# A change to a kernel

A Trainium2 kernel in raw Bass. Each change is traced through the code before it is run; then its result is given, and at the end why.

## The inputs

The reference program's inputs, by name, type and shape:

~~~text
x: float32 [2, 2048, 512]
ctx_1024: float32 [2, 77, 512]
L0_attn_W_in: float32 [1552, 512]
L0_attn_conv_w: float32 [1536, 4]
L0_attn_conv_b: float32 [1536]
L0_attn_A_param: float32 [16]
L0_attn_dt_bias: float32 [16]
L0_attn_W_out: float32 [512, 512]
L0_xattn_q_w: float32 [512, 512]
L0_xattn_q_b: float32 [512]
L0_xattn_k_w: float32 [512, 512]
L0_xattn_k_b: float32 [512]
L0_xattn_v_w: float32 [512, 512]
L0_xattn_v_b: float32 [512]
L0_xattn_o_w: float32 [512, 512]
L0_xattn_o_b: float32 [512]
L0_ffn_slot_query: float32 [1, 16, 512]
L0_ffn_d_Wq: float32 [512, 512]
L0_ffn_d_Wk: float32 [512, 512]
L0_ffn_d_Wv: float32 [512, 512]
L0_ffn_d_Wo: float32 [512, 512]
L0_ffn_d_bq: float32 [512]
L0_ffn_d_bk: float32 [512]
L0_ffn_d_bv: float32 [512]
L0_ffn_d_bo: float32 [512]
L0_ffn_c_Wq: float32 [512, 512]
L0_ffn_c_Wk: float32 [512, 512]
L0_ffn_c_Wv: float32 [512, 512]
L0_ffn_c_Wo: float32 [512, 512]
L0_ffn_c_bq: float32 [512]
L0_ffn_c_bk: float32 [512]
L0_ffn_c_bv: float32 [512]
L0_ffn_c_bo: float32 [512]
L0_ffn_e_ln_g: float32 [16, 512]
L0_ffn_e_ln_b: float32 [16, 512]
L0_ffn_e_W1: float32 [16, 512, 2048]
L0_ffn_e_b1: float32 [16, 2048]
L0_ffn_e_Wg: float32 [16, 512, 2048]
L0_ffn_e_bg: float32 [16, 2048]
L0_ffn_e_W2: float32 [16, 2048, 512]
L0_ffn_e_b2: float32 [16, 512]
~~~

## The kernel

This version passes the check below. Parts that the changes do not touch are left out, as marked.

~~~python
from contextlib import ExitStack
import concourse.bass as bass
import concourse.mybir as mybir
F32 = mybir.dt.float32
ALU = mybir.AluOpType
ACT = mybir.ActivationFunctionType
AX = mybir.AxisListType
P = 128
BATCH, SEQ, D = 2, 2048, 512
TOKENS = BATCH * SEQ
TILES = TOKENS // P
CHUNKS = SEQ // P
KC = D // P
HEADS = 16
HD = D // HEADS
HG = P // HD
GROUPS = HEADS // HG
# ... lines 18 to 37 left out
PAIRS = ((8, 9), (10, 11), (0, 1), (2, 3), (4, 5), (6, 7))
NP = len(PAIRS)
NX = 2
NCB = NP - NX
# ... lines 42 to 48 left out
class Stage:
    def __init__(self, nc, tag, arena=None, room=0, lends=False):
        self.nc, self.tag, self.stack, self.arena, self.room, self.used, self.taken, self.lends = nc, tag, ExitStack(), arena, room, 0, [], lends
    def __enter__(self):
        return self
    def __exit__(self, *a):
# ... lines 55 to 57 left out
        return self.stack.__exit__(*a)
    def sb(self, name, shape):
# ... lines 60 to 66 left out
        return self.stack.enter_context(self.nc.sbuf_tensor(f"{self.tag}_{name}", shape, F32))
    def banks(self, n=8):
        return [self.stack.enter_context(self.nc.psum_tensor(f"{self.tag}_bank{i}", [P, 512], F32)) for i in range(n)]
# ... lines 70 to 103 left out
def cb_pairs(q):
    return NCB * (q // NP) + max(0, q % NP - NX + 1)
def x_pairs(q):
    return NX * (q // NP) + min(q % NP + 1, NX)
def project_pair(nc, pe, hold, q, bank):
    s, b = hold["mix"], q // NP
    if q % NP == 0:
        pe.wait_ge(hold["xT_in"][b % 2], 16 * (b // 2 + 1))
    wait_later(pe, s["proj_out"], q - 1)
    for i, m in enumerate(PAIRS[q % NP]):
        for k in range(KC):
            last = nc.tensor.matmul(bank[:, i * BT:(i + 1) * BT], hold["win"][:, k, m * P:(m + 1) * P],
                                    hold["xT"][b % 2][:, k, :], start=(k == 0), stop=(k == KC - 1))
    last.then_inc(s["proj_done"], 1)
def take_pair(nc, act, hold, q, bank):
    s, b, taps, convb = hold["mix"], q // NP, hold["taps"], hold["convb"]
    m0 = PAIRS[q % NP][0]
    proj, conv = hold["proj"][b % 2], hold["conv"][b % 2]
    act.wait_ge(s["proj_done"], q + 1)
    if q >= 2 * NP:
        act.wait_ge(s["convCB"], cb_pairs(q - 2 * NP))
        act.wait_ge(s["y_done"], 2 * (b - 2) + 2)
    if b:
        act.wait_ge(s["proj_out"], q - NP + 1)
        nc.scalar.activation(proj[:, m0:m0 + 2, 0:HALO], hold["proj"][(b - 1) % 2][:, m0:m0 + 2, BT:BT + HALO], ACT.Copy).then_inc(s["halo_done"], 1)
    nc.scalar.activation(proj[:, m0:m0 + 2, HALO:], bank[:].rearrange("p (m t) -> p m t", m=2), ACT.Copy).then_inc(s["halo_done"], 1)
# ... lines 130 to 132 left out
def halo_steps(q):
    return q + 1 + max(0, q + 1 - NP)
def weigh_taps(nc, act, hold, q):
    s, b, taps = hold["mix"], q // NP, hold["taps"]
    m0, n = PAIRS[q % NP][0], x_pairs(q)
    proj, product = hold["proj"][b % 2], hold["product"][(n - 1) % 2]
# ... lines 139 to 142 left out
    for k in range(HALO):
        for i in range(2):
            last = nc.scalar.activation(product[:, k, i, :], proj[:, m0 + i, k:k + BT], ACT.Copy, scale=taps[:, m0 + i, k:k + 1])
    last.then_inc(s["prod_done"], 1)
def add_taps(nc, pool, hold, q):
    s, b = hold["mix"], q // NP
    m0, n = PAIRS[q % NP][0], x_pairs(q)
    conv, product = hold["conv"][b % 2][:, m0:m0 + 2, :], hold["product"][(n - 1) % 2]
    pool.wait_ge(s["proj_out"], q + 1)
    pool.wait_ge(s["prod_done"], n)
    for k in range(HALO):
        if k:
            pool.wait_ge(s["convX_step"], 2 * (n - 1) + k)
        last = nc.gpsimd.tensor_tensor(conv, conv, product[:, k, :, :], ALU.add)
        last.then_inc(s["convX_step"] if k < HALO - 1 else s["convX"], 1)
def convolve(nc, dve, hold, q):
    s, b, taps = hold["mix"], q // NP, hold["taps"]
    m0, n = PAIRS[q % NP][0], cb_pairs(q)
    proj, conv = hold["proj"][b % 2], hold["conv"][b % 2]
    dve.wait_ge(s["proj_out"], q + 1)
    dve.wait_ge(s["halo_done"], halo_steps(q))
    if b == 0:
        dve.wait_ge(s["halo_zeros"], 1)
    for k in range(HALO):
        if k:
            dve.wait_ge(s["conv_step"], 2 * (n - 1) + k)
        for i in range(2):
            last = nc.vector.scalar_tensor_tensor(conv[:, m0 + i, :], proj[:, m0 + i, k:k + BT], taps[:, m0 + i, k:k + 1],
                                                  conv[:, m0 + i, :], ALU.mult, ALU.add)
        last.then_inc(s["conv_step"] if k < HALO - 1 else s["convCB"], 1)
def tables_stage(nc, io, hold):
    with Stage(nc, "tab", hold["arena"], PROJ0_AT, lends=True) as st:
        wdt = st.sb("wdt", [P, KC, HD])
        xblk = [st.sb(f"xblk{i}", [P, SEQ]) for i in range(3)]
        bias = st.sb("bias", [P, 1])
        apar = st.sb("apar", [P, 1])
        zabs = st.sb("zabs", [P, BATCH, 512])
        zrelu = st.sb("zrelu", [P, BATCH, 512])
        zexp = zln = zabs
        arow = zrelu
        atok = st.sb("atok", [P, BATCH, HEADS, CHUNKS])
        carry = st.sb("carry", [P, BATCH, HEADS, CHUNKS])
        cum = st.sb("cum", [P, BATCH, HEADS, CHUNKS])
        neg = st.sb("neg", [P, BATCH, HEADS, CHUNKS])
        pos = st.sb("pos", [P, BATCH, HEADS, CHUNKS])
        cume = st.sb("cume", [P, BATCH, HEADS, CHUNKS])
        within = st.sb("within", [P, BATCH, HEADS, CHUNKS])
        norm = st.sb("norm", [P, HEADS, CHUNKS])
        rnorm = st.sb("rnorm", [P, HEADS, CHUNKS])
        tri = st.sb("tri", [P, P])
        ones = st.sb("ones", [P, P])
        wk = shaped(hold["z"][:].rearrange("p b m d -> p (b m d)"), [P, KC, D])
        rate = st.sb("rate", [P, BATCH, CHUNKS, HEADS])
        rateT = st.sb("rateT", [P, 2 * BATCH, P])
        wv = st.sb("wv", [P, KC, D])
        wq, wkT = hold["q_w"], hold["o_w"]
        spare = Place(hold["space"], hold["rows_at"], hold["rows_at"] + 2048)
        ctxT = spare.sb([P, KC, BATCH * CTX])
        kb = st.sb("kb", [P, GROUPS])
        qb = st.sb("qb", [P, GROUPS])
        bk = st.sb("bk", [P, GROUPS])
        vb = st.sb("vb", [CTX, D])
# ... lines 205 to 211 stand in the diff
                    "dt_ready", "softplus", "logs", "dt_steps", "a_ready", "a_turned", "atok_ready", "cum_ready", "exp_ready",
                    "sums1", "sums2", "carry_steps", "norm_steps", "tables_ready", "tables_done", "rates_turned", "rates_out", "rates_stored", "k_ready", "v_ready", "vtok_ready",
                    "q_ready", "sq_ready", "m1_ready", "kbias_ready", "kbd_done", "m1_done")
        blk_in = [st.sem(f"blk_in{i}") for i in range(3)]
        win_in = [st.sem(f"win_in{i}") for i in range(3)]
        QB = SEQ // 512
        def small_loads(act):
            act.wait_ge(s["zeros"], 3)
            for q in range(QB):
                act.dma_start(bias[HD * q:HD * q + HEADS, :], io["dt_bias"].rearrange("(h o) -> h o", o=1)).then_inc(s["small"], 16)
                act.dma_start(apar[HD * q:HD * q + HEADS, :], io["A_param"].rearrange("(h o) -> h o", o=1)).then_inc(s["small"], 16)
        SMALL_AP = 2 * QB * 16
        with nc.Block() as block:
            @block.sync
            def _(sp):
                def token_rows(i):
                    b, k = i // KC, i % KC
                    if i >= 3:
                        sp.wait_ge(s["blk_used"], i - 2)
                    sp.dma_start(xblk[i % 3][:], io["xT"][k * P:(k + 1) * P, b * SEQ:(b + 1) * SEQ]).then_inc(blk_in[i % 3], 16)
                def weights_in(dst, src, sem):
                    sp.dma_start(dst[:], src.rearrange("(k p) n -> p k n", p=P)).then_inc(sem, 16)
                def projection_weights(i):
                    n = (2, 0, 1)[i] * D
                    sp.dma_start(hold["win"][:, :, n:n + D], io["WinT"][:, n:n + D].rearrange("(k p) n -> p k n", p=P)).then_inc(win_in[i], 16)
                def mixer_tokens(b):
                    sp.dma_start(hold["xT"][b][:], io["xT"][:, b * BT:(b + 1) * BT].rearrange("(k p) n -> p k n", p=P)).then_inc(hold["xT_in"][b], 16)
                weights_in(wk, io["k_w"], s["kw_in"])
                sp.dma_start(ctxT[:], io["ctxT"].rearrange("(k p) n -> p k n", p=P)).then_inc(s["ctx_in"], 16)
                sp.dma_start(kb[:], io["k_b"]).then_inc(s["kb_in"], 16)
                projection_weights(0)
                mixer_tokens(0)
                sp.wait_ge(s["zeros"], 1)
                sp.dma_start(wdt[:, :, 0:HEADS], io["WinT"][:, CONV:].rearrange("(k p) n -> p k n", p=P)).then_inc(s["wdt_in"], 16)
                token_rows(0)
                token_rows(1)
                sp.dma_start(hold["taps"][:], io["conv_w"]).then_inc(s["taps_in"], 16)
                sp.dma_start(hold["convb"][:], io["conv_b"]).then_inc(s["taps_in"], 16)
                weights_in(wv, io["v_w"], s["vw_in"])
                token_rows(2)
                sp.dma_start(vb[:], broadcast(io["v_b"].rearrange("(o n) -> o n", o=1), [CTX, D])).then_inc(s["vb_in"], 16)
                for i in range(3, 2 * KC):
                    token_rows(i)
                projection_weights(1)
                projection_weights(2)
                sp.dma_start(slotT[:], io["slotT"].rearrange("(k p) n -> p k n", p=P)).then_inc(s["slot_in"], 16)
                for dst, src in ((qb, io["d_bq"]), (bk, io["d_bk"])):
                    sp.dma_start(dst[:], src).then_inc(s["slot_in"], 16)
                weights_in(wq, io["d_Wq"], s["qw_in"])
                weights_in(wkT, io["d_WkT"], s["kT_in"])
                mixer_tokens(1)
                weights_in(hold["wout"], io["WoutT"], hold["mixer_in"])
                sp.wait_ge(s["rates_out"], 1)
                for b in range(BATCH):
                    for i in range(2):
                        sp.dma_start(io["rates"].rearrange("(i c b g) t -> i b c g t", i=2, b=BATCH, g=GROUPS)[i, b], rateT[:, 2 * b + i, :]).then_inc(s["rates_stored"], 16)
# ... lines 268 to 270 left out
            def _(pool):
# ... lines 272 to 286 left out
                nc.gpsimd.memset(hold["proj"][0][:, :, 0:HALO], 0.0).then_inc(hold["mix"]["halo_zeros"], 1)
# ... lines 288 to 292 left out
            def _(pe):
# ... lines 294 to 324 left out
                def project(q):
                    pe.wait_ge(win_in[q // 2], 16)
                    project_pair(nc, pe, hold, q, PROJ[q % 2])
                pe.wait_ge(s["consts"], 1)
                keep_busy(6)
                keys()
                project(0)
                pe.wait_ge(s["wdt_in"], 16)
                step_sizes(0)
                step_sizes(1)
                values(0)
                step_sizes(2)
                step_sizes(3)
                values(1)
                step_sizes(4)
                project(1)
                step_sizes(5)
                step_sizes(6)
                step_sizes(7)
                project(2)
                turn_steps(1)
                turn_steps(0)
                pe.wait_ge(s["atok_ready"], BATCH)
                nc.tensor.matmul(bank[0][:], tri[:], atok[:], start=True, stop=True)
                nc.tensor.matmul(bank[1][:], ones[:], atok[:], start=True, stop=True).then_inc(s["sums1"], 1)
                project(3)
                pe.wait_ge(s["exp_ready"], 1)
                pe.wait_ge(s["cum_ready"], 1)
                nc.tensor.matmul(bank[0][:], tri[:], neg[:], start=True, stop=True)
                nc.tensor.matmul(bank[1][:], ones[:], neg[:], start=True, stop=True).then_inc(s["sums2"], 1)
                project(4)
                pe.wait_ge(s["qw_in"], 16)
                pe.wait_ge(s["slot_in"], 3 * 16)
                for g in range(GROUPS):
                    for k in range(KC):
                        last = nc.tensor.matmul(bank[2][:, g * SLOTS:(g + 1) * SLOTS], wq[:, k, g * P:(g + 1) * P], slotT[:, k, :],
                                                start=(k == 0), stop=(k == KC - 1))
                last.then_inc(s["q_ready"], 1)
                project(5)
                pe.wait_ge(s["tables_done"], BATCH)
                pe.wait_ge(s["vtok_ready"], BATCH)
                for b in range(BATCH):
                    for i in range(2):
                        last = nc.tensor.transpose(RATES[:, (2 * b + i) * P:(2 * b + i + 1) * P], rate[:, b, i * 8:(i + 1) * 8, :], hold["ident"][:])
                last.then_inc(s["rates_turned"], 1)
                pe.wait_ge(s["kT_in"], 16)
                pe.wait_ge(s["sq_ready"], 1)
                pe.wait_ge(s["norm_steps"], 1)
                for k in range(KC):
                    for g in range(GROUPS):
                        last = nc.tensor.matmul(M1[k][:, g * HG * SLOTS:(g + 1) * HG * SLOTS], wkT[:, g, k * P:(k + 1) * P],
                                                sqbd[:, g, :, :], start=True, stop=True)
                    last.then_inc(s["m1_ready"], 1)
                pe.wait_ge(s["rates_out"], 1)
                for g in range(GROUPS):
                    half = (g % 2) * HG * SLOTS
# ... lines 381 to 386 stand in the diff
                act.wait_ge(s["small"], SMALL_AP)
                def take(q):
                    take_pair(nc, act, hold, q, PROJ[q % 2])
                    if q < NX:
                        weigh_taps(nc, act, hold, q)
                act.wait_ge(s["taps_in"], 2 * 16)
                take(0)
                for b in range(BATCH):
                    act.wait_ge(s["blk_used"], KC * (b + 1))
                    nc.scalar.activation(zabs[:, b, :], bank[b][:], ACT.Abs, bias=bias[:]).then_inc(s["softplus"], 1)
                    act.wait_ge(s["softplus"], 2 * b + 1)
                    nc.scalar.activation(zexp[:, b, :], zabs[:, b, :], ACT.Exp, scale=-1.0).then_inc(s["softplus"], 1)
                    if b == 0:
                        take(1)
                for b in (1, 0):
                    act.wait_ge(s["softplus"], 2 * b + 2)
                    nc.scalar.activation(zln[:, b, :], zexp[:, b, :], ACT.Ln, bias=1.0).then_inc(s["logs"], 1)
                take(2)
                act.wait_ge(s["cum_ready"], 1)
                nc.scalar.activation(neg[:], cum[:], ACT.Exp, scale=-1.0).then_inc(s["exp_ready"], 1)
                nc.scalar.activation(pos[:], cum[:], ACT.Exp).then_inc(s["exp_ready"], 1)
                act.wait_ge(s["exp_ready"], 1)
                nc.scalar.activation(hold["decay"][:], neg[:, 0, :, :].rearrange("p h c -> p c h"), ACT.Copy).then_inc(s["tables_ready"], 1)
                for q in range(3, NP):
                    take(q)
                act.wait_ge(s["rates_turned"], 1)
                nc.scalar.activation(rateT[:].rearrange("p i t -> p (i t)"), RATES[:], ACT.Copy).then_inc(s["rates_out"], 1)
                for k in range(KC):
                    act.wait_ge(s["m1_ready"], k + 1)
                    nc.scalar.activation(hold["m1"][:, k, :], M1[k][:, 0:SROWS], ACT.Copy).then_inc(s["m1_done"], 1)
            def running_sums(dve, sums, carry, out, first, before):
                def flat(x):
                    return x[:].rearrange("p b h c -> p (b h c)")
                n = BATCH * HEADS * CHUNKS
                dve.wait_ge(s["carry_steps"], first)
                nc.vector.tensor_tensor_scan(flat(carry)[:, 1:n], flat(within)[:, 0:n - 1], before[:, 0:n - 1], 0.0, ALU.mult, ALU.add).then_inc(s["carry_steps"], 1)
                dve.wait_ge(s["carry_steps"], first + 1)
                nc.vector.memset(carry[:, :, :, 0], 0.0).then_inc(s["carry_steps"], 1)
                dve.wait_ge(s["carry_steps"], first + 2)
                return nc.vector.tensor_tensor(flat(out), sums, flat(carry), ALU.add)
            @block.vector
            def _(dve):
                nc.vector.memset(within[:], 1.0).then_inc(s["carry_steps"], 1)
                dve.wait_ge(s["carry_steps"], 1)
                nc.vector.memset(within[:, :, :, 0], 0.0).then_inc(s["carry_steps"], 1)
                dve.wait_ge(s["small"], SMALL_AP)
                dve.wait_ge(s["kb_in"], 16)
                dve.wait_ge(s["k_ready"], 1)
                for i in range(GROUPS // 2):
                    gs = slice(2 * i, 2 * i + 2)
                    last = nc.vector.tensor_tensor(hold["k"][:, :, gs, :].rearrange("p b g s -> p g b s"),
                                                   bank[2 + i][:].rearrange("p (g r) -> p g r", g=2)[:, :, 0:BATCH * CTX].rearrange("p g (b s) -> p g b s", b=BATCH),
                                                   broadcast(kb[:, gs].unsqueeze(2).unsqueeze(3), [P, 2, BATCH, CTX]), ALU.add)
                last.then_inc(s["kbd_done"], 1)
                dve.wait_ge(s["vb_in"], 16)
                for b in range(BATCH):
                    dve.wait_ge(s["v_ready"], b + 1)
# ... lines 444 to 474 left out
                for h in range(HG):
# ... lines 476 to 479 left out
                for q in range(NX + 1, NP):
# ... lines 481 to 540 left out
def mixer_parts(nc, io, hold, st):
# ... lines 542 to 544 left out
    scores = st.sb("scores", [P, HG, GROUPS, P])
# ... lines 546 to 552 left out
    bank, SC = hold["banks"], hold["score_banks"]
    PROJ, BTURN, XTURN, SCORE = bank[0:2], bank[2], bank[3], [SC[:, i, :] for i in range(4)]
# ... lines 555 to 559 left out
    rate_v = io["rates"].rearrange("(c h n) t -> c h n t", c=CHUNKS, h=HG)
    LAST = CHUNKS - 1
    LAST_PAIR = BLOCKS * NP - 1
    def load_turned(sp, b):
        sp.wait_ge(s["proj_done"], NP * (b - 1))
        sp.dma_start(hold["xT"][b % 2][:], io["xT"][:, b * BT:(b + 1) * BT].rearrange("(k p) n -> p k n", p=P)).then_inc(xT_in[b % 2], 16)
    def load_rates(sp, c):
        wait_later(sp, s["yT_done"], 2 * (c - 1))
        for h in range(HG):
# ... lines 569 to 577 left out
    def project(pe, q):
        if q <= LAST_PAIR:
            project_pair(nc, pe, hold, q, PROJ[q % 2])
# ... lines 581 to 594 left out
    def score(pe, c):
        at, conv = (c % 2) * P, hold["conv"][c // 2 % 2]
        wait_later(pe, s["res_done"], 2 * c)
        for g in range(GROUPS):
            for h in range(HG):
# ... lines 600 to 608 left out
    def weigh_steps(pe, c):
# ... lines 610 to 614 left out
        pe.wait_ge(s["scores_masked"], HG * c + HG)
        for g in range(GROUPS):
            for h in range(HG):
                hh = g * HG + h
# ... lines 619 to 631 left out
    def take(act, q):
        if q <= LAST_PAIR:
            take_pair(nc, act, hold, q, PROJ[q % 2])
            if q % NP < NX:
# ... lines 636 to 648 left out
    def mask_scores(dve, c):
        dve.wait_ge(s["scores_done"], c + 1)
        for h in range(HG):
            nc.vector.tensor_tensor(scores[:, h, :, :], SCORE[h].rearrange("p (g l) -> p g l", g=GROUPS),
                                    broadcast(hold["tri"][:].unsqueeze(1), [P, GROUPS, P]), ALU.mult).then_inc(s["scores_masked"], 1)
    def advance_state(dve, c):
        dve.wait_ge(s["y_done"], c + 1)
        dve.wait_ge(s["state_done"], c + 1)
        for h in range(HG):
            r = slice(h * HD, (h + 1) * HD)
            last = nc.vector.tensor_tensor(state[r, :, r], STATE[r, :].rearrange("p (g q) -> p g q", g=GROUPS)[:, :, r], state[r, :, r], ALU.add)
        last.then_inc(s["state_added"], 1)
    def rate_outputs(dve, c):
        dve.wait_ge(s["y_done"], c + 1)
        dve.wait_ge(rate_in[c % 2], 16 * HG * (c // 2 + 1))
        wait_later(dve, s["out_done"], 2 * c)
        for b in range(BATCH):
            nc.vector.tensor_tensor(yT[:, b, :], Y[:], rateT[c % 2][:, b * GROUPS:(b + 1) * GROUPS, :].rearrange("p g t -> p (g t)"), ALU.mult).then_inc(s["yT_done"], 1)
    def residual(dve, c):
        u = c % 2
        dve.wait_ge(x_arrived[u], 16 * (c // 2 + 1))
        wait_later(dve, s["x1_done"], c - 1)
        for b in range(BATCH):
            dve.wait_ge(s["out_done"], 2 * c + b + 1)
            nc.vector.tensor_tensor(xr[u][:, b, :], outputs(c)[b], x_in[u][:, b, :], ALU.add).then_inc(s["res_done"], 1)
    def norm(dve, c):
        u = c % 2
        dve.wait_ge(s["res_done"], 2 * c + 2)
        wait_later(dve, s["x1_done"], c - 1)
        norm_stats(nc, s["ln_step"], [xr[u][:, b, :] for b in range(BATCH)], stats[u])
        norm_factors(nc, dve, s["ln_step"], LN_STEPS * c, BATCH, stats[u])
        nc.vector.scalar_tensor_tensor(stats[u][:, :, 11:12], stats[u][:, :, 6:7], -1.0, stats[u][:, :, 9:10], ALU.mult, ALU.mult).then_inc(s["stats_done"], 1)
    return dict(load_turned=load_turned, load_rates=load_rates, load_residual=load_residual, store=store, project=project, turn=turn, score=score,
                add_to_state=add_to_state, weigh_steps=weigh_steps, project_out=project_out, take_b=take_b, take=take, normalise=normalise,
                weigh_x=weigh_x, mask_scores=mask_scores, advance_state=advance_state, rate_outputs=rate_outputs, residual=residual, norm=norm,
                state=state, x1_stored=x1_stored, last_pair=LAST_PAIR)
def ring_turn(n):
    return n - sum(at < n for at in EXTRA_AT)
def prefetch(sp, io, ring, ring_in, turn):
    n = next(i for i in range(2 * UNITS) if i not in EXTRA_AT and ring_turn(i) == turn)
    fetch_unit(sp, io, ring[:, turn, :], ring_in[turn], n // UNITS, n % UNITS)
def fetch_half(sp, io, dst, arrived, e, unit, j):
    kind, half = unit // 2, unit % 2
    if kind < 2:
        src = (io["e_W1"], io["e_Wg"])[kind].rearrange("e (p k) f -> e p (k f)", p=P)[e, :, half * UNIT + j * HALF:half * UNIT + (j + 1) * HALF]
    else:
        src = io["e_W2"].rearrange("e (q p s) n -> e q p (s n)", q=4, p=P)[e, 2 * half + j, :, :]
    sp.dma_start(dst, src).then_inc(arrived, 16)
def fetch_unit(sp, io, dst, arrived, e, unit):
    kind, half = unit // 2, unit % 2
    if kind < 2:
        src = (io["e_W1"], io["e_Wg"])[kind].rearrange("e (p k) f -> e p (k f)", p=P)[bass.ds(e, 1), :, half * UNIT:(half + 1) * UNIT]
        sp.dma_start(dst, src.rearrange("o p f -> (o p) f")).then_inc(arrived, 16)
    else:
        src = io["e_W2"].rearrange("e (q p s) n -> e p q (s n)", q=4, p=P)[bass.ds(e, 1), :, 2 * half:2 * half + 2, :]
        sp.dma_start(dst.rearrange("p (q n) -> p q n", q=2), src.rearrange("o p q n -> (o p) q n")).then_inc(arrived, 16)
MIXER_OVER = 7
LATE_ROWS = {1: CHUNKS - 2, 2: CHUNKS - 1}
LATE_STORES = {2: CHUNKS - 2, 3: CHUNKS - 1}
SLOT_WEIGHTS = {4: ("dwv", "d_Wv"), 5: ("dwo", "d_Wo")}
# ... lines 709 to 716 stand in the diff
            combine = combine_parts(nc, io, hold, ct)
            cross_rows(nc, io, hold, ring, ring_in, st, first, slots, combine)
def cross_rows(nc, io, hold, ring, ring_in, st, first, slots, combine):
    wq, wo, qbias = hold["q_w"], hold["o_w"], hold["qbias"]
    space = hold["space"]
    b = Place(space, B_AT + UNIT // 2, C_AT)
    ob = b.sb([P, D])
    x1 = [b.sb([P, D]) for i in range(2)]
    x1T = b.sb([P, KC, P])
    c = Place(space, C_AT, D_AT)
    prT = c.sb([CTX, HEADS, P])
    pr = c.sb([P, HEADS, CTX])
    qT = c.sb([P, GROUPS, P])
    top = c.sb([P, HEADS])
    den = c.sb([P, HEADS])
    rden = c.sb([P, HEADS])
    d = Place(space, hold["rows_at"], hold["rows_at"] + 2048)
    yT = d.sb([P, KC, P])
    x1b = [d.sb([P, D]) for i in range(2)]
    xr = d.sb([P, D])
    d = Place(space, hold["tiles_at"], SPACE - 238 - GROUPS)
    x2T = [d.sb([P, KC, P]) for i in range(2)]
    x2 = [d.sb([P, D]) for i in range(2)]
    sp_pr = d.sb([P, SM, P])
    sp_prT = d.sb([P, SROWS])
    d = Place(space, SPACE - 100, SPACE)
    stats = d.sb([P, 1, 13])
    tile_top, new_top, drop, shift, alpha, last_alpha, tile_sum = (d.sb([P, SM]) for i in range(7))
    SC, (TO, AV, TOK, SLOT) = hold["score_banks"], hold["banks"]
    mix = hold["mix"]
    scores = SC[:, :, 0:HG * CTX].rearrange("p i (h s) -> p i h s", s=CTX)
    probs = pr[:].rearrange("p (i h) s -> p i h s", i=HG)
    s = st.sems("ob_in", "zeros", "mix_turned", "x1T_done", "q_done", "qT_done", "sc_done", "masked", "top_done", "shifted", "exp_done",
                "den_done", "rden_done", "normed", "pr_turned", "prT_done", "av_done", "yT_done", "o_done", "x1b_done",
                "res_done", "ln_step", "stats_done", "x2_done", "x2_turned", "x2T_done", "slot_sc", "slot_step", "slot_shift", "slot_alpha", "slot_exp", "slot_sum",
                "slot_turned", "sp_prT_done", "z_done", "z_added")
    x1_in, x2_stored, x2T_stored = st.pair("x1_in"), st.pair("x2_stored"), st.pair("x2T_stored")
    LAST = TILES - 1
    def load(sp, t, u):
        wait_later(sp, s["mix_turned"], t - 1)
        wait_later(sp, s["x1b_done"], t - 1)
        sp.dma_start(x1[u][:], io["x1"][bass.ds(t * P, P), :]).then_inc(x1_in[u], 16)
    def store_x2(sp, t, u):
        sp.wait_ge(s["x2_done"], t + 1)
        sp.dma_start(io["x2"][bass.ds(t * P, P), :], x2[u][:]).then_inc(x2_stored[u], 16)
    def store_x2T(sp, t, u):
        sp.wait_ge(s["x2T_done"], t + 1)
        sp.dma_start(io["x2T"][bass.ds(t * P, P), :], x2T[u][:].rearrange("p k t -> p (k t)")).then_inc(x2T_stored[u], 16)
    def turn_x1(pe, t, u, half):
        pe.wait_ge(x1_in[u], 16 * (half + 1))
        if isinstance(t, int) and t == 0:
            pe.wait_ge(mix["state_added"], CHUNKS - 1)
        wait_later(pe, s["z_added"], 2 * (t - 3))
        wait_later(pe, s["x1T_done"], t)
        for k in range(KC):
            last = nc.tensor.transpose(TOK[:, k * P:(k + 1) * P], x1[u][:, k * P:(k + 1) * P], hold["ident"][:])
# ... lines 773 to 782 left out
    def score(pe, t, b):
        pe.wait_ge(s["qT_done"], t + 1)
        if isinstance(t, int) and t == 0:
            pe.wait_ge(mix["scores_masked"], HG * CHUNKS)
        wait_later(pe, s["prT_done"], HG * t)
        for g in range(GROUPS):
            for h in range(HG):
# ... lines 790 to 792 left out
    def turn_probs(pe, t):
        pe.wait_ge(s["normed"], t + 1)
        for g in range(GROUPS):
            for h in range(HG):
                last = nc.tensor.transpose(SC[0:CTX, g, h * P:(h + 1) * P], pr[:, h * GROUPS + g, :], hold["ident"][:])
            last.then_inc(s["pr_turned"], 1)
    def weigh_values(pe, t, b):
        pe.wait_ge(s["qT_done"], min(t + 2, TILES) if isinstance(t, int) else t + 2)
        for g in range(GROUPS):
            pe.wait_ge(s["prT_done"], GROUPS * t + g + 1)
            for i in range(HG):
                h, r = g * HG + i, i * HD
# ... lines 805 to 847 left out
        for m, to in enumerate((TOK, TO)):
# ... lines 849 to 878 left out
    def take_probsT(act, t):
        wait_later(act, s["av_done"], t)
        for g in range(GROUPS):
            act.wait_ge(s["pr_turned"], GROUPS * t + g + 1)
            nc.scalar.activation(prT[:, g * HG:(g + 1) * HG, :].rearrange("p h t -> p (h t)"), SC[0:CTX, g, :], ACT.Copy).then_inc(s["prT_done"], 1)
# ... lines 884 to 896 left out
    def take_scores(dve, t, causal):
        src = scores
        dve.wait_ge(s["sc_done"], t + 1)
        wait_later(dve, s["pr_turned"], HG * t)
        if causal:
            nc.vector.tensor_tensor(probs, src, broadcast(hold["mask"][:].unsqueeze(1).unsqueeze(2), [P, HG, GROUPS, CTX]), ALU.add).then_inc(s["masked"], 1)
            src = probs
            dve.wait_ge(s["masked"], 1 if t == 0 else 2)
        nc.vector.tensor_reduce(top[:].rearrange("p (i h) -> p i h", i=HG), src, AX.X, ALU.max).then_inc(s["top_done"], 1)
        dve.wait_ge(s["top_done"], t + 1)
        nc.vector.tensor_tensor(probs, src, broadcast(top[:].rearrange("p (i h) -> p i h", i=HG).unsqueeze(3), [P, HG, GROUPS, CTX]),
# ... lines 908 to 917 left out
        first = 3 * t
# ... lines 919 to 976 left out
        alone(TILES - 2, TILES - 1)
    def before(t, tiles):
        return not isinstance(t, int) or t >= tiles
    def ahead(t, tiles):
        return not isinstance(t, int) or t + tiles <= LAST
    END = CHUNKS - 1
    MAIN = first["last_pair"]
    with nc.Block() as block:
        @block.sync
        def _(sp):
            first["load_rates"](sp, 0)
            first["load_residual"](sp, 0)
            first["load_rates"](sp, 1)
            for c in range(CHUNKS):
                if c % 2 and c // 2 + 2 < BLOCKS:
                    first["load_turned"](sp, c // 2 + 2)
                if c + 1 <= END:
                    first["load_residual"](sp, c + 1)
                if 1 <= c and c + 1 <= END:
                    first["load_rates"](sp, c + 1)
                if c >= 2:
                    first["store"](sp, c - 2)
                if c == 1:
                    for dst, src in ((hold["q_w"], io["q_w"]), (hold["o_w"], io["o_w"])):
                        sp.dma_start(dst[:], src.rearrange("(k p) n -> p k n", p=P)).then_inc(hold["cross_in"], 16)
                    sp.dma_start(hold["qbias"][:], io["q_b"]).then_inc(hold["cross_in"], 16)
                if c == END - 1:
                    sp.wait_ge(mix["proj_done"], MAIN + 1)
                    for u in range(2):
                        sp.wait_ge(first["x1_stored"][u], 16)
                    load(sp, 0, 0)
                    load(sp, 1, 1)
                    sp.dma_start(ob[:], broadcast(io["o_b"].rearrange("(o n) -> o n", o=1), [P, D])).then_inc(s["ob_in"], 16)
            def step(t, u, half, seq):
                if ahead(t, 2):
                    load(sp, t + 2, u)
                if before(t, 1):
                    store_x2(sp, t - 1, 1 - u)
                    store_x2T(sp, t - 1, 1 - u)
                if isinstance(t, int) and t in LATE_STORES:
                    first["store"](sp, LATE_STORES[t])
                if isinstance(t, int) and t == LAST - 1:
                    slots["fetch_extra"](sp, 0)
                    sp.wait_ge(s["q_done"], TILES)
                    sp.wait_ge(s["x1b_done"], TILES)
                    slots["fetch_extra"](sp, 1)
            tiles(sp, step)
            sp.wait_ge(s["av_done"], TILES)
            slots["fetch_rows"](sp)
            slots["fetch_extra"](sp, 2)
            sp.wait_ge(s["res_done"], TILES)
            slots["fetch_biases"](sp)
            store_x2(sp, LAST, 1)
            store_x2T(sp, LAST, 1)
            slots["stream"](sp)
            combine["feed"](sp)
# ... lines 1033 to 1039 stand in the diff
                first["score"](pe, c)
                first["project"](pe, q)
                first["add_to_state"](pe, c)
                first["weigh_steps"](pe, c)
                first["project"](pe, q + 1)
                first["project_out"](pe, c)
                first["project"](pe, q + 2)
            first["turn"](pe, END)
            pe.wait_ge(hold["cross_in"], 3 * 16)
            turn_x1(pe, 0, 0, 0)
            first["score"](pe, END)
            queries(pe, 0)
            turn_x1(pe, 1, 1, 0)
            first["weigh_steps"](pe, END)
            score(pe, 0, 0)
            queries(pe, 1)
            first["project_out"](pe, END)
            def step(t, u, half, seq):
                turn_probs(pe, t)
                if ahead(t, 2):
                    turn_x1(pe, t + 2, u, half + 1)
                if at_end(t):
                    slots["keep_busy"](pe, 4, 5)
                weigh_values(pe, t, seq(0))
                if before(t, 1):
                    turn_x2(pe, t - 1, 1 - u)
                if at_end(t):
                    slots["keep_busy"](pe, 2, 5)
                    project_out(pe, t)
                    slot_scores(pe, t - 1, 1 - u)
                    return
                if ahead(t, 1):
                    score(pe, t + 1, seq(1))
                if before(t, 1):
                    slot_scores(pe, t - 1, 1 - u)
                project_out(pe, t)
                if before(t, 1):
                    turn_slots(pe, t - 1)
                if ahead(t, 2):
                    queries(pe, t + 2)
                if before(t, 1):
                    weigh_tokens(pe, t - 1, 1 - u)
            tiles(pe, step)
            slots["turn_tokens"](pe, 0)
            slots["output_bias"](pe)
            turn_x2(pe, LAST, 1)
            turn_slots(pe, LAST - 1)
            slot_scores(pe, LAST, 1)
            weigh_tokens(pe, LAST - 1, 0)
            slots["attend"](pe, 0, (0, 1))
            turn_slots(pe, LAST)
            weigh_tokens(pe, LAST, 1)
            slots["attend"](pe, 0, (2, 3))
            slots["turn_tokens"](pe, 1)
            slots["multiply"](pe)
            combine["start"](pe, slots)
            combine["multiply"](pe, slots)
        @block.scalar
        def _(act):
            first["take"](act, NP)
            for c in range(END):
                q = 3 * c + NP + 1
# ... lines 1102 to 1153 left out
        def _(dve):
# ... lines 1155 to 1157 left out
            def taps(q):
                if q <= MAIN and q % NP >= NX:
                    convolve(nc, dve, hold, q)
            for c in range(END):
                q = 3 * c + NP + 1
# ... lines 1163 to 1228 left out
        def _(pool):
            nc.gpsimd.memset(first["state"][:], 0.0).then_inc(mix["zeros"], 1)
            for q in range(NP, MAIN + 1):
                if q % NP < NX:
# ... lines 1233 to 1253 left out
def expert_parts(nc, io, hold, ring, ring_in, st):
# ... lines 1255 to 1277 left out
    hold["kb2"] = d.sb([P, BATCH, GROUPS, HG * SLOTS])
# ... lines 1279 to 1295 left out
    kbd = shaped(gu[:], [P, GROUPS, BATCH, HG, SLOTS])
    vbd = shaped(guT[:].rearrange("p i r -> p (i r)"), [P, GROUPS, BATCH, HG, SLOTS])
    TO, AV, TOK, SLOT = hold["banks"]
    bank = hold["all_banks"] = [hold["score_banks"][:, i, :] for i in range(4)] + [AV, SLOT, TOK, TO]
# ... lines 1300 to 1335 left out
        first = isinstance(e, int) and e == 0
# ... lines 1337 to 1490 left out
    def attend(pe, b, groups):
        half = HG * SLOTS
# ... lines 1493 to 1562 left out
    def value_outputs(pe):
        pe.wait_ge(s["cwo_in"], 16)
        pe.wait_ge(s["tail_dve"], VBD_DONE)
        half = HG * SLOTS
# ... lines 1567 to 1574 left out
    def own_rows(hh):
        r = slice(hh * HD, (hh + 1) * HD)
        return r, AO[r, :].rearrange("p (gb h q) -> p gb h q", h=HG, q=SLOTS)[:, :, hh, :].rearrange("p (g b) q -> p g b q", g=GROUPS)
# ... lines 1578 to 1617 left out
    def normalise(dve):
# ... lines 1619 to 1678 left out
        for src, dst, bias_, ready in ((bank[4], kbd, cbk, K_DONE), (bank[5], vbd, cbv, V_DONE)):
            dve.wait_ge(s["tail_pe"], ready)
            for hh in range(HG):
# ... lines 1682 to 1715 left out
    bank = hold["all_banks"]
# ... lines 1717 to 1896 left out
                softmax_shift(pool, i + 2, u)
                softmax_norm(pool, i + 2, u)
        steps(pool, step)
    return dict(feed=feed, start=start, multiply=multiply, activate=activate, normalise=normalise_all, shift=shift)
def decoder_layer(nc, io):
    with Stage(nc, "all") as keep:
        ring = keep.sb("ring", [P, UNITS, UNIT])
        ring_in = [nc.alloc_semaphore(f"ring_in{i}") for i in range(UNITS)]
        hold = dict(
            arena=ring[:].rearrange("p u n -> p (u n)"),
            ident=keep.sb("ident", [P, P]),
            tri=keep.sb("tri", [P, P]),
            kbias=keep.sb("kbias", [P, SM]),
            top=keep.sb("top", [P, BATCH, SM]),
            sum=keep.sb("sum", [P, BATCH, SM]),
            z=keep.sb("z", [P, BATCH, SM, D]),
            dwv=keep.sb("dwv", [P, KC, D]),
            dwo=keep.sb("dwo", [P, KC, D]),
            space=keep.sb("space", [P, SPACE]),
            slot_w_in=nc.alloc_semaphore("slot_w_in"),
        )
        space = hold["space"]
        free = ring[:, UNITS - EXTRA, :]
        n = T2 * D
        hold["x2T"] = [shaped(free[:, i * n:(i + 1) * n], [P, T2, KC, P]) for i in range(2)]
        hold["x2"] = [shaped(free[:, (2 + i) * n:(3 + i) * n], [P, T2, D]) for i in range(2)]
        hold["x2T_in"], hold["x2_in"] = keep.pair("x2T_in"), keep.pair("x2_in")
        late = space[:, C_AT:C_AT + UNIT]
        n = BATCH * KC * SROWS
        hold["m2"] = shaped(late[:, 0:n], [P, BATCH, KC, SROWS])
        hold["vo"] = shaped(late[:, n:n + BATCH * SM * D], [P, BATCH, SM, D])
        with Stage(nc, "att") as att:
            d = Place(space, D_AT, SPACE)
            hold["o_w"] = d.sb([P, KC, D])
            hold["v"] = d.sb([CTX, BATCH, D])
            hold["mask"] = d.sb([P, CTX])
            hold["k"] = d.sb([P, BATCH, GROUPS, CTX])
            hold["rows_at"] = d.at
            d.sb([P, 4 * D])
            hold["m1"] = d.sb([P, KC, SROWS])
            hold["tiles_at"] = d.at
            hold["q_w"] = Place(space, B_AT, B_AT + UNIT).sb([P, KC, D])
            hold["qbias"] = Place(space, SPACE - 238 - GROUPS, SPACE - 238).sb([P, GROUPS])
            hold["cross_in"] = att.sem("cross_in")
            with Stage(nc, "mxw") as mxw:
                a = Place(space, A_AT, A_AT + UNIT)
                hold["win"] = Place(space, B_AT + UNIT // 2, D_AT).sb([P, KC, CONV])
                hold["wout"] = a.sb([P, KC, D])
                hold["x1_spare"] = a.sb([P, BATCH, D])
                hold["taps"] = a.sb([P, CT, TAPS])
                hold["convb"] = a.sb([P, CT])
                hold["decay"] = a.sb([P, CHUNKS, HEADS])
                hold["xT"] = [shaped(hold["arena"][:, XT_AT + i * KC * BT:XT_AT + (i + 1) * KC * BT], [P, KC, BT]) for i in range(2)]
                hold["conv"] = [shaped(hold["arena"][:, at:at + CT * BT], [P, CT, BT]) for at in (CONV0_AT, CONV1_AT)]
                hold["proj"] = [shaped(hold["arena"][:, at:at + CT * PROJ_W], [P, CT, PROJ_W]) for at in (PROJ0_AT, PROJ1_AT)]
                hold["product"] = [w[:].rearrange("p k n -> p (k n)")[:, 0:HALO * 2 * BT].rearrange("p (k m t) -> p k m t", k=HALO, m=2) for w in (hold["dwv"], hold["dwo"])]
# ... lines 1953 to 1958 stand in the diff
          "q_w": "L0_xattn_q_w", "q_b": "L0_xattn_q_b", "k_w": "L0_xattn_k_w", "k_b": "L0_xattn_k_b", "v_w": "L0_xattn_v_w",
          "v_b": "L0_xattn_v_b", "o_w": "L0_xattn_o_w", "o_b": "L0_xattn_o_b"}
for _n in ("d_Wq", "d_Wv", "d_Wo", "d_bq", "d_bk", "d_bv", "c_Wk", "c_Wv", "c_Wo", "c_bq", "c_bk", "c_bv", "c_bo",
           "e_W1", "e_b1", "e_Wg", "e_bg", "e_W2"):
    INPUTS[_n] = "L0_ffn_" + _n
def kernel(**inputs):
    import concourse.bacc as bacc
    import numpy as np
    from concourse.bass_utils import run_bass_kernel_spmd
    x = np.asarray(inputs["x"]).reshape(TOKENS, D)
    arrays = {name: np.ascontiguousarray(inputs[of]) for name, of in INPUTS.items()}
    arrays["x"] = np.ascontiguousarray(x)
    arrays["xT"] = np.ascontiguousarray(x.T)
    arrays["ctxT"] = np.ascontiguousarray(np.asarray(inputs["ctx_1024"]).reshape(BATCH * CTX, D).T)
    arrays["WinT"] = np.ascontiguousarray(np.asarray(inputs["L0_attn_W_in"]).T)
    arrays["WoutT"] = np.ascontiguousarray(np.asarray(inputs["L0_attn_W_out"]).T)
    slot = np.asarray(inputs["L0_ffn_slot_query"]).reshape(SLOTS, D)
    rows = [slot] + [np.broadcast_to(np.asarray(inputs["L0_ffn_" + n]), (SLOTS, D)) for n in ("d_bo", "e_ln_g", "e_ln_b")] + [np.asarray(inputs["L0_ffn_e_b2"]).reshape(SLOTS, D)]
    rows = np.stack([np.tile(r.reshape(1, SLOTS, P, 4), (BATCH, 1, 1, 1)).transpose(3, 0, 1, 2).reshape(P, P) for r in rows], axis=1)
    arrays["slot_rows"] = np.ascontiguousarray(rows)
    arrays["slotT"] = np.ascontiguousarray(slot.T)
    arrays["d_WkT"] = np.ascontiguousarray(np.asarray(inputs["L0_ffn_d_Wk"]).T)
    arrays["c_WqT"] = np.ascontiguousarray(np.asarray(inputs["L0_ffn_c_Wq"]).T)
    arrays["conv_w"] = np.ascontiguousarray(arrays["conv_w"].reshape(CT, P, TAPS).transpose(1, 0, 2))
    for name in ("conv_b", "q_b", "k_b", "d_bq", "d_bk", "d_bv", "c_bq", "c_bk", "c_bv"):
        arrays[name] = np.ascontiguousarray(arrays[name].reshape(-1, P).T)
    nc = bacc.Bacc("TRN2", target_bir_lowering=False, num_devices=1)
    io = {name: nc.dram_tensor(f"in_{name}", a.shape, F32, kind="ExternalInput").ap() for name, a in arrays.items()}
    io["out"] = nc.dram_tensor("out", [TOKENS, D], F32, kind="ExternalOutput").ap()
    io["rates"] = nc.dram_tensor("scratch_rates", [BATCH * CHUNKS * HEADS, P], F32).ap()
    io["x1"] = nc.dram_tensor("scratch_x1", [TOKENS, D], F32).ap()
    io["x2"] = nc.dram_tensor("scratch_x2", [TOKENS, D], F32).ap()
    io["x2T"] = nc.dram_tensor("scratch_x2T", [TOKENS, D], F32).ap()
    decoder_layer(nc, io)
    got = run_bass_kernel_spmd(nc, [{f"in_{name}": a for name, a in arrays.items()}], core_ids=[0])
    return got.results[0]["out"].reshape(BATCH, SEQ, D)
~~~

## The check

Each version is built for the chip and then run in the instruction-level simulator with its race detector on. The run must end, and the outputs must be finite and agree with the reference within bounds. A version can fail by a data race, a semaphore race, a deadlock, NaN or inf, wrong values, a read of memory that it has not written, or a refusal by the build. The simulator fills memory that was never written with NaN and refuses most reads of bytes that still belong to an earlier tile. The race detector takes semaphore waits and drains, with what follows from them, as order. Queue order serves between TensorE's matmuls and transposes, except in the row-tile case below; on another engine it does not order a compute instruction's write after an earlier compute instruction's read, whatever the distance. It also counts as data races, when nothing orders them, two engines on one PSUM bank and 32-partition quadrant, reads included; two matmuls from different row tiles of one tiling mode into one bank and quadrant; and two Pool instructions in which different Q7 cores both read or both write the same 16 partitions, the cores being counted from each operand's start partition. A wait on an engine's compute instruction covers its earlier compute instructions. Most reads of SBUF or PSUM bytes last written under another tensor's name are refused, padding included.

## Change 1, to the kernel above

~~~diff
--- before.py
+++ after.py
@@ -205,7 +205,8 @@
         vtok = hold["v"]
         slotT = st.sb("slotT", [P, KC, SLOTS])
         sqbd = spare.sb([P, GROUPS, HG, SLOTS])
-        bank = st.banks()
+        proj, turns = hold["banks"][0:2], hold["banks"][2:4]
+        bank = [hold["score_banks"][:, i, :] for i in range(4)] + [b[:] for b in turns + proj]
         PROJ, RATES = bank[6:8], bank[5]
         M1, KBIAS = (bank[0], bank[1], bank[3], bank[4]), bank[5]
         s = st.sems("consts", "zeros", "small", "wdt_in", "ctx_in", "kb_in", "kw_in", "vw_in", "qw_in", "kT_in", "vb_in", "slot_in", "taps_in", "blk_used",
@@ -381,6 +382,7 @@
                     last = nc.tensor.matmul(KBIAS[half:half + HG * SLOTS, g // 2:g // 2 + 1], sqbd[:, g, :, :], bk[:, g:g + 1],
                                             start=True, stop=True)
                 last.then_inc(s["kbias_ready"], 1)
+                project_pair(nc, pe, hold, NP, PROJ[0])
             @block.scalar
             def _(act):
                 small_loads(act)
@@ -709,8 +711,6 @@
 FIRST_UNITS = {6: 0, 7: 1, CHUNKS - 2: 2, CHUNKS - 1: 3, CHUNKS: 4, CHUNKS + 1: 5}
 def tokens_stage(nc, io, hold, ring, ring_in):
     with Stage(nc, "mix", hold["arena"], PROJ1_AT) as mt:
-        hold["banks"] = mt.banks(4)
-        hold["score_banks"] = mt.stack.enter_context(nc.psum_tensor("mix_scores", [P, HG, 512], F32))
         first = mixer_parts(nc, io, hold, mt)
         with Stage(nc, "crs") as st, Stage(nc, "exp") as et, Stage(nc, "cmb") as ct:
             slots = expert_parts(nc, io, hold, ring, ring_in, et)
@@ -1033,7 +1033,6 @@
         @block.tensor
         def _(pe):
             pe.wait_ge(mix["zeros"], 1)
-            first["project"](pe, NP)
             for c in range(END):
                 q = 3 * c + NP + 1
                 first["turn"](pe, c)
@@ -1953,6 +1952,8 @@
                 hold["xT_in"] = mxw.pair("xT_in")
                 hold["mixer_in"] = mxw.sem("mixer_in")
                 hold["mix"] = mxw.sems(*MIXER_SEMS)
+                hold["banks"] = mxw.banks(4)
+                hold["score_banks"] = mxw.stack.enter_context(nc.psum_tensor("mix_scores", [P, HG, 512], F32))
                 tables_stage(nc, io, hold)
                 tokens_stage(nc, io, hold, ring, ring_in)
 INPUTS = {"conv_w": "L0_attn_conv_w", "conv_b": "L0_attn_conv_b", "A_param": "L0_attn_A_param", "dt_bias": "L0_attn_dt_bias",
~~~

### Trace

1. The hunks.
- Hunk 1: `tables_stage` stops allocating eight banks. `bank[0:4]` become `score_banks[:, 0..3, :]`, `bank[4:6]` become `banks[2:4]`, `bank[6:8]` become `banks[0:2]`.
- Hunk 2: `project_pair(..., NP, PROJ[0])` (q = 6) ends the TensorE stream of the tables stage. It touches `xT_in[1]`, `proj_out`, `proj_done`, `win`, `xT[1]`.
- Hunk 3: the PSUM allocations leave `tokens_stage`.
- Hunk 4: `first["project"](pe, NP)` leaves the TensorE stream of `cross_rows`.
- Hunk 5: `banks` and `mix_scores` are allocated in `mxw`, before `tables_stage`.

2. PSUM space. Four tensors `[P, 512]` fp32 take one 2 KiB bank each. `[P, HG, 512]` with HG = 128 / 32 = 4 takes 8 KiB, four banks. The total is 8 of 8. `tables_stage` no longer calls `st.banks()`, so nothing printed adds a ninth.

3. Do names resolve? `turns + proj` joins two lists. `b[:]` gives access patterns, and each `score_banks[:, i, :]` is `[P, 512]`. Uses such as `bank[0][:]`, `RATES[:, ...]`, `M1[k][:, 0:SROWS]` and `bank[2 + i][:].rearrange(...)` index an access pattern, a form the mixer's `SCORE[h].rearrange` also uses. `project_pair` slices `bank[:, i * BT:(i + 1) * BT]`, and `take_pair` reads `bank[:]`. The comprehension's `b` is local to it. `hold["banks"]` is set before `tables_stage` is called. Lines 294 to 324 and 444 to 479, which use the banks, are left out.

4. Are the eight entries still distinct banks? Slice i of `mix_scores` starts at i × 2048 bytes and fills exactly one bank. The Trainium skill, "PSUM — Partial Sum Buffer", states that collisions and the zero region of a first matmul go by bank and quadrant. The one-to-one map therefore keeps every wait of the tables stage guarding the same pair of accesses.

5. Does q = 6 land where it is read? Tables `PROJ = bank[6:8]`, so `PROJ[0]` is `banks[0]`. The mixer has `PROJ = bank[0:2]` with `bank = hold["banks"]`, and `take(act, 6)` reads `PROJ[6 % 2]` = `banks[0]`. The tensor and its name are the same, so the read is not refused as another tensor's bytes. With BT × 2 = 512 columns, i = 0 and 1 fill the bank, each group opening with `start=(k == 0)`. The i = 1 start clears bits only after group 0 has finished, and data stays.

6. Inputs of the moved matmuls. b = 6 // 6 = 1 and q % NP = 0, so `pe.wait_ge(xT_in[1], 16 * (0 + 1))` waits for 16. `mixer_tokens(1)` supplies it in the same stage. It sits on the SP queue before `sp.wait_ge(s["rates_out"], 1)`, behind waits on `zeros` and `blk_used` that are met early, so no cycle forms. `PAIRS[0] = (8, 9)` reads `win` columns 1024 to 1279. `projection_weights(0)` loads n = 2 × 512 onward, and `project(0)` already waited on `win_in[0]` on this engine. `xT[1]` lies in the arena at `XT_AT + KC * BT`, already loaded there during this stage by the unchanged DMA. It is now also read there. Whether a tables tile overlaps it depends on constants that are left out.

7. Write after read on `banks[0]`. Its last reader is `take(4)` (4 % 2 = 0). `wait_later(pe, s["proj_out"], q - 1)` waits for 5, the count after takes 0 to 4. The increment of `proj_out` is in lines 130 to 132, left out; consumers wait for `q + 1`, which fits one per take. The bank read in `take_pair` is on ScalarE, and a wait on that engine's later instruction covers the earlier ones. `take(4)` needs only `proj_done` ≥ 5, given by `project(4)`, so the wait is met. `take(5)` reads `banks[1]`, a different bank.

8. Neighbours on TensorE. The preceding matmuls write `KBIAS` = `bank[5]` = `banks[3]`, and `M1` writes score banks 0, 1, 3 and `banks[2]`. ScalarE copies `M1[k]` and VectorE may read `KBIAS` while q = 6 runs in `banks[0]`; none shares its bank. The new matmuls use the full 128 rows, so no row-tile conflict arises.

9. Semaphore counts. `proj_done` is in `hold["mix"]`, owned by `mxw`, and lives across both stages. It goes 1 to 6 for q = 0 to 5, then 7 at q = 6, as before. In the tables stage `take(5)` waits for ≥ 6. The increment to 7 is ordered only after `proj_out` ≥ 5 directly, yet ScalarE runs `take(5)` before the copy that raises `rates_out`, and TensorE waits `rates_out` ≥ 1 before the `KBIAS` loop. So 7 follows that wait. `take(act, 6)` waits for ≥ 7. `load_turned(sp, 2)` waits for 6 × 1 = 6 before overwriting `xT[0]`; `load_turned(sp, 3)` waits for 12 before `xT[1]`. Both are unchanged.

10. Waits removed with hunk 4: `xT_in[1]` ≥ 16 and `proj_out` ≥ 5. Both now stand earlier on the same engine, so q = 7 is still covered; q = 7 waits for `proj_out` ≥ 6 itself. `first["turn"](pe, 0)` writes `banks[2]` and `banks[3]`, read in the tables stage as `M1[3]` and `KBIAS`. Those physical banks were reused across the block boundary before as well; the closing lines of the stage (55 to 57, 481 to 540) are left out. Nothing printed writes `banks[0]` between q = 6 and `take(act, NP)`; q = 8 waits for `proj_out` ≥ 7.

11. Forecast. No certain fault appears. The riskiest new access is the q = 6 write into `banks[0]`, closed by `proj_out` ≥ 5 before it and `proj_done` ≥ 7 after it. The remaining risk lies in unprinted bank uses and the stage boundary. The version should pass.

Verdict before the run: it passes the check (chance of passing: 85 in 100).

### Result

The version passed the check. It also gave the right result on a Trainium2 chip.

## Why change 1 passed

A near version read memory that it had not written, or went out of bounds:

~~~text
RuntimeError: Attempt to read data for psum tensor mix_bank2 (id: 12) accessed memory that's potentially conflicting with
  - tab_bank6 (line 69, 
~~~

From that version to this one:

~~~diff
--- before.py
+++ after.py
@@ -206,5 +206,6 @@
         slotT = st.sb("slotT", [P, KC, SLOTS])
         sqbd = spare.sb([P, GROUPS, HG, SLOTS])
-        bank = st.banks()
+        proj, turns = hold["banks"][0:2], hold["banks"][2:4]
+        bank = [hold["score_banks"][:, i, :] for i in range(4)] + [b[:] for b in turns + proj]
         PROJ, RATES = bank[6:8], bank[5]
         M1, KBIAS = (bank[0], bank[1], bank[3], bank[4]), bank[5]
@@ -711,7 +712,4 @@
 def tokens_stage(nc, io, hold, ring, ring_in):
     with Stage(nc, "mix", hold["arena"], PROJ1_AT) as mt:
-        hold["score_banks"] = mt.stack.enter_context(nc.psum_tensor("mix_scores", [P, HG, 512], F32))
-        b_turn, x_turn, *proj = mt.banks(4)
-        hold["banks"] = proj + [b_turn, x_turn]
         first = mixer_parts(nc, io, hold, mt)
         with Stage(nc, "crs") as st, Stage(nc, "exp") as et, Stage(nc, "cmb") as ct:
@@ -1955,4 +1953,6 @@
                 hold["mixer_in"] = mxw.sem("mixer_in")
                 hold["mix"] = mxw.sems(*MIXER_SEMS)
+                hold["banks"] = mxw.banks(4)
+                hold["score_banks"] = mxw.stack.enter_context(nc.psum_tensor("mix_scores", [P, HG, 512], F32))
                 tables_stage(nc, io, hold)
                 tokens_stage(nc, io, hold, ring, ring_in)
~~~

The riskiest spot is the pair q = NP = 6, now written in `tables_stage` and read in `tokens_stage`. It holds because both sides use one tensor. `hold["banks"] = mxw.banks(4)` is allocated before both stages. `turns + proj` makes `bank[6]`, the tables `PROJ[0]`, equal to `hold["banks"][0]`, which is also the mixer's `PROJ[0]` read by `first["take"](act, NP)`. Order comes from `wait_later(pe, s["proj_out"], q - 1)` before the write and `act.wait_ge(s["proj_done"], q + 1)`, a wait for 7, before the read.

The near version kept `bank = st.banks()`, so the pair went into `tab_bank6`. The mixer then allocated its own tensors, and `b_turn, x_turn, *proj = mt.banks(4)` made `mix_bank2` its `PROJ[0]`, over the same bytes. The message names this pair; the refused read is likely the PSUM copy in `take_pair`. The deciding rule comes from the check and the message: most reads of bytes last written under another tensor's name are refused, and this one was.

The Trainium skill, "PSUM — Partial Sum Buffer", states that bytes keep their data until overwritten. The near version might therefore have read the right values on a chip; that was not run. The kernel before the change also had separate `tab` and `mix` banks, but there each pair was written and read within one stage.

The trace in hindsight. The forecast was right. Step 5 decided it: `PROJ[0]` is `banks[0]` in both stages, under one name, which is what the near version lacked. Step 7 rested on left-out lines for the `proj_out` increment and for `wait_later`. Step 6 left the arena overlap of `xT[1]` to unprinted constants. Steps 3 and 10 left unprinted bank uses and the stage boundary open; step 8 guessed that VectorE reads `KBIAS`. The pass settles those doubts for the simulator, and the separate chip run gave the right result.

To carry over. When a matmul moves into an earlier stage than its reader, check that writer and reader index the same PSUM tensor, allocated in a scope covering both stages. A read through a second tensor placed over the same bank, of bytes last written under the first one's name, is refused by the check.
